# A change to a kernel

A Trainium2 kernel in raw Bass. Each change is traced through the code before it is run; then its result is given, and at the end why.

## The inputs

From the reference program:

~~~python
kernel_name = 'mk_sandwich_d1_jaxref_r8_8c529c'
~~~

The reference program's inputs, by name, type and shape:

~~~text
L0_attn_queries: float32 [8, 512, 128]
L0_attn_keys: float32 [1, 512, 128]
L0_attn_values: float32 [1, 512, 128]
L0_attn_Wq_w: float32 [128, 128]
L0_attn_Wq_b: float32 [128]
L0_attn_Wk_w: float32 [128, 128]
L0_attn_Wk_b: float32 [128]
L0_attn_Wv_w: float32 [128, 128]
L0_attn_Wv_b: float32 [128]
L0_ffn_in_proj_w: float32 [384, 128]
L0_ffn_in_proj_b: float32 [384]
L0_ffn_out_proj_w: float32 [128, 128]
L0_ffn_out_proj_b: float32 [128]
L0_ffn_ln1_g: float32 [128]
L0_ffn_ln1_b: float32 [128]
L0_ffn_ln2_g: float32 [128]
L0_ffn_ln2_b: float32 [128]
L0_ffn_wg: float32 [128, 8]
L0_ffn_w1: float32 [8, 128, 512]
L0_ffn_b1: float32 [8, 512]
L0_ffn_w2: float32 [8, 512, 128]
L0_ffn_b2: float32 [8, 128]
~~~

## The kernel

This version passes the check below. Parts that the changes do not touch are left out, as marked.

~~~python
import math
import numpy as np
P = 128
D = 128
B = 8
S = 512
G = S // P
# ... lines 8 to 13 stand in the diff
QB = 4
NQ = NH * B // QB
TC = S // P
PARTS = 3
PRODUCTS = [(0, 0), (1, 0), (2, 0), (0, 1), (1, 1), (0, 2)]
# ... lines 19 to 24 left out
QPG = 2
# ... lines 26 to 30 left out
        self.engine, self.sem, self.passed, self.base, self.n = engine, sem, passed, 0, 0
    def done(self, ins):
        ins.then_inc(self.sem, 1)
        self.n += 1
        return ins
    def wait(self):
        if isinstance(self.base, int):
            self.engine.wait_ge(self.sem, self.base + self.n)
        else:
            hold(self.engine, self.sem, self.base + self.n, self.passed)
    def enter(self, i, per):
        self.fixed, self.per, self.base, self.n = self.base + self.n, per, i * per + (self.base + self.n), 0
    def leave(self, times):
        assert self.n == self.per, (self.n, self.per)
        self.base, self.n = self.fixed + times * self.per, 0
def build(nc, x, keys, values, wq, bq, wk, bk, wv, bv, win, bin_, wout, bout,
# ... lines 47 to 52 left out
    ADD, SUB, MUL, MAX = ALU.add, ALU.subtract, ALU.mult, ALU.max
    with ExitStack() as ctx:
        def sb(name, shape, dt=F32):
            return ctx.enter_context(nc.sbuf_tensor(name, shape, dt))
        def sem(name):
            return ctx.enter_context(nc.semaphore(name))
        q_dram = nc.dram_tensor("q_parts_dram", (PARTS, P, B * S), BF16, kind="Internal").ap()
        k_dram = nc.dram_tensor("k_rows_dram", (NH, KROWS, S), BF16, kind="Internal").ap()
        a_dram = nc.dram_tensor("attended_dram", (B, NH, DH + 1, S), F32, kind="Internal").ap()
        inv_dram = nc.dram_tensor("inverses_dram", (NH // G, S // D, B, D), F32, kind="Internal").ap()
        ps = ctx.enter_context(nc.psum_tensor("ps", [P, 8, 512], F32))
        X = sb("X", [P, G, B, D])
        XN = sb("XN", [P, G, B, D])
        w_in = sb("w_in", [P, 7, D])
        wT = sb("wT", [P, 7, D])
        bias_col = sb("bias_col", [P, 6])
        bv_row = sb("bv_row", [P, D])
        rows = sb("rows", [P, 5, D])
        wg_sb = sb("wg_sb", [P, E])
        w1T = sb("w1T", [P, 2, FC, D])
# ... lines 73 to 79 stand in the diff
        ident16 = sb("ident16", [P, P], BF16)
        upper = sb("upper", [P, P], BF16)
        all_ones = sb("all_ones", [P, P], BF16)
        same_row = sb("same_row", [P, P])
        first_e = sb("first_e", [P, T * E])
        first_t = sb("first_t", [P, T * E])
        space1, space2, space3 = sb("space1", [P, 4096]), sb("space2", [P, 6144]), sb("space3", [P, 4096])
        space4, space5, space6 = sb("space4", [P, 4096]), sb("space5", [P, 4096]), sb("space6", [P, 4096])
        space7, space8 = sb("space7", [P, 2048]), sb("space8", [P, 2048])
        def view(space, lo, dims, dt=F32, parts=P):
            n = int(np.prod(dims))
            words = n if dt == F32 else n // 2
            v = space[0:parts, lo:lo + words]
            if dt != F32:
                v = v.bitcast(dt)
            names = "abcd"[:len(dims)]
            if len(dims) == 1:
                return v
            return v.rearrange(f"p ({' '.join(names)}) -> p {' '.join(names)}", **dict(zip(names[1:], dims[1:])))
        featT = view(space1, 0, [B, S])
        INV = view(space1, 3072, [B, D])
        YT = view(space1, 0, [G, B, P])
        YT_tiles = view(space1, 0, [G, NT, B, 16])
        q_parts = view(space2, 0, [PARTS, B * S], BF16)
# ... lines 104 to 113 stand in the diff
        v_heads = view(space5, 2048, [TC, NH, 32])
        OT = view(space5, 0, [G, B, P])
        kv_in = view(space6, 0, [2, TC, D])
        kvT = view(space6, 1024, [2, S])
        k_rest = view(space6, 2048, [2, S])
        k_parts = view(space6, 3072, [PARTS, S], BF16)
# ... lines 120 to 128 stand in the diff
        den_sb = sb("den_sb", [P, D])
        st6p = sb("st6p", [P, B, 6])
# ... lines 131 to 139 left out
        st6 = sb("st6", [P, B, 6])
        small = sb("small", [P, 5, B])
        SC = sb("SC", [P, 2 * G, 16, B])
        PC = sb("PC", [P, 2 * G, 16, B])
        mx, sm2 = sb("mx", [P, 2 * G, 16]), sb("sm2", [P, 2 * G, 16])
# ... lines 145 to 163 stand in the diff
        s_ql = [sem(f"stack_loaded{j}") for j in range(4)]
        s_full, s_free = sem("rows_scored"), sem("rows_reduced")
        s_split, s_shift = sem("max_split"), sem("shift_loaded")
        s_sc, s_pr = sem("columns_scored"), sem("probs_ready")
        s_v = sem("v_head_ready")
        s_pv, s_pve = sem("pv_ready"), sem("pv_evacuated")
        s_ast = [sem("attended_stored0"), sem("attended_stored1")]
# ... lines 171 to 179 stand in the diff
        (s_ex, s_ext, s_et, s_av, s_ot) = (sem(n) for n in
            ("probs2_spread", "probs2_turned", "probs2T_copied", "attended2_ready", "attended2_copied"))
        (s_op, s_n3, s_y1, s_lg, s_oh, s_ge, s_cnt, s_gate) = (sem(n) for n in
            ("out_projected", "norm3_done", "y1_ready", "logits_ready", "expert_masks_ready", "gate_exp_done",
             "tokens_counted", "weights_ready"))
        (s_xp, s_we, s_moe, s_n4, s_aff, s_n5, s_y2, s_out) = (sem(n) for n in
# ... lines 186 to 196 stand in the diff
            mean, diff, var, inv = (small[:, j, :] for j in range(4))
            ch.done(dve.tensor_tensor(mean, me, mo, ADD))
            ch.done(dve.tensor_tensor(diff, me, mo, SUB))
            ch.done(dve.tensor_tensor(var, m2e, m2o, ADD))
            ch.wait()
            ch.done(dve.scalar_tensor_tensor(small[:, 4, :], diff, D / 4.0, diff, MUL, MUL))
            ch.done(dve.tensor_scalar(mean, mean, 0.5, None, MUL))
            ch.wait()
            ch.done(dve.tensor_tensor(var, var, small[:, 4, :], ADD))
            ch.wait()
            dve.tensor_scalar(var, var, 1.0 / D, EPS, MUL, ADD).then_inc(s_var, 1)
            dve.wait_ge(s_sd, k + 1)
# ... lines 209 to 216 stand in the diff
            act.activation(small[:, 2, :], small[:, 2, :], ACT.Sqrt).then_inc(s_sd, 1)
        def project_q(act, b):
# ... lines 219 to 232 stand in the diff
            sp.wait_ge(s_out, 16 * G)
        def pool_norm(pool, ch, src, dst):
# ... lines 235 to 266 left out
        def pool_input(pool, ch, g):
# ... lines 268 to 270 left out
            pool.tensor_tensor(XN[:, g], A[:, g], bcast(rows[:, 4, :], B), ADD).then_inc(s_r3, 1)
# ... lines 272 to 274 left out
        def dve_statistics(dve, ready, g, src):
            hold(dve, ready, g + 1, s_passed_dve)
            for b in range(B):
# ... lines 278 to 285 stand in the diff
                if not isinstance(g, int):
                    hold(pool, s_ext, 2 * q - 2, s_passed_pool)
                for h in range(NH2):
                    pool.tensor_tensor(
                        EX[:, half, 4 * h:4 * h + 4, :].rearrange("p t (m n) -> p t m n", n=16),
                        PC[:, q, 4 * h:4 * h + 4, :].rearrange("p t (m o) -> p t m o", o=1).broadcast_to([P, 4, B, 16]),
                        same_row[:].rearrange("p (o m n) -> p o m n", o=1, n=16).broadcast_to([P, 4, B, 16]),
# ... lines 293 to 305 stand in the diff
            with pool.Fori(0, G) as g:
                hold(pool, s_n3, g + 1, s_passed_pool)
# ... lines 308 to 310 left out
                pool.tensor_tensor(A[:, g], A[:, g], bcast(rows[:, 1, :], B), ADD).then_inc(s_y1, 1)
# ... lines 312 to 335 left out
        def back_end_pe(pe):
# ... lines 337 to 340 left out
            def project(g):
# ... lines 342 to 344 left out
                for j, first in ((3, 6), (4, 4)):
                    for half in range(2):
                        mm = pe.matmul(ps[:, first + half, :], wT[:, j, :], same(YT[:, g])[:, half * 512:half * 512 + 512],
                                       start=True, stop=True)
                    mm.then_inc(s_pj, 1)
                pe.wait_ge(s_qkv, 3 * g + 1)
                for t in range(NT):
                    mm = pe.matmul(ps[:, 6 + t // 4, (t % 4) * P:(t % 4 + 1) * P], YT[:, g, t, :],
# ... lines 353 to 386 stand in the diff
                    pe.wait_ge(s_msk, q)
                for t in range(4):
                    for h in range(NH2):
                        rows_h = slice(HD2 * h, HD2 * h + HD2)
# ... lines 391 to 401 stand in the diff
                if q + 1 < 2 * G:
                    scores2(q + 1)
                for pair in range(2):
# ... lines 405 to 407 left out
                    for k in range(8):
                        mm = pe.transpose(ps[:, 4 + 2 * pair + k // 4, (k % 4) * P:(k % 4 + 1) * P],
# ... lines 410 to 431 left out
            for g in range(G):
                pe.wait_ge(s_yt, 2 * G + 2 * g + 2)
                for b in range(B):
                    col = (g * B + b) * E
                    mm = pe.matmul(ps[:, 0, col:col + E], YT[:, g, b, :], wg_sb[:], start=True, stop=True)
            mm.then_inc(s_lg, 1)
# ... lines 438 to 444 stand in the diff
                    pe.wait_ge(s_gate, 1)
                if t >= 4:
                    pe.wait_ge(s_we, t - 3)
                for half in range(2):
                    pe.matmul(ps[:, bank + half, :], ones_stack[:], c_stack[:, half * 512:half * 512 + 512],
                              start=True, stop=False)
                    mm = pe.matmul(ps[:, bank + half, :], YT[:, t // B, t % B, :],
# ... lines 452 to 454 left out
        def back_end_act(act):
            def project(g):
                act.wait_ge(s_t, g + 1)
                for half in range(2):
                    act.copy(YT_tiles[:, g, :, 4 * half:4 * half + 4, :].rearrange("p t b n -> p b t n"),
                             ps[:, 4 + half, :].rearrange("p (b t n) -> p b t n", b=4, n=16)).then_inc(s_yt, 1)
                for j, dst, first in ((0, QF, 6), (1, KF, 4)):
                    act.wait_ge(s_pj, 3 * g + j + 1)
                    act.activation(same(dst[:, g % 2]), ps[:, first:first + 2, :].rearrange("p a b -> p (a b)"),
                                   ACT.Identity, bias=bias_col[:, 3 + j:4 + j]).then_inc(s_qkv, 1)
                act.wait_ge(s_pj, 3 * g + 3)
# ... lines 466 to 478 stand in the diff
                               ACT.Exp, scale=1.0 / math.sqrt(HD2)).then_inc(s_e2, 1)
            softmax_exp(0)
            for q in range(2 * G):
                g, half = q // QPG, q % QPG
# ... lines 483 to 498 left out
            for g in range(G):
                act.wait_ge(s_t, G + g + 1)
                for half in range(2):
                    act.copy(same(YT[:, g, 4 * half:4 * half + 4]), ps[:, 2 * g + half, :]).then_inc(s_yt, 1)
            act.wait_ge(s_oh, 1)
            act.activation(gexp[:], lsub[:], ACT.Exp).then_inc(s_ge, 1)
# ... lines 505 to 513 stand in the diff
                                  bcast(same_row[:], 16), MUL).then_inc(s_msk, 1)
                hold(dve, s_msk, q + 1, s_passed_dve)
                ch.done(dve.tensor_reduce(SC[:, q], SM[:].rearrange("p a (m n) -> p a m n", n=16), AX.X, ADD))
# ... lines 517 to 519 left out
                dve.tensor_tensor(SC[:, q], SC[:, q], mx[:, q].rearrange("p (a o) -> p a o", o=1).broadcast_to([P, 16, B]),
                                  SUB).then_inc(s_sub, 1)
            def normalise(q):
# ... lines 523 to 527 left out
                dve.tensor_tensor(PC[:, q], PC[:, q], sm2[:, q].rearrange("p (a o) -> p a o", o=1).broadcast_to([P, 16, B]),
                                  MUL).then_inc(s_soft, 1)
# ... lines 530 to 534 left out
            for g in range(G):
# ... lines 536 to 542 stand in the diff
            ch.done(dve.tensor_reduce(lmax[:], L, AX.X, MAX))
            ch.wait()
            ch.done(dve.tensor_tensor(lsub[:].rearrange("p (t e) -> p t e", e=E), L, over_e(lmax), SUB))
# ... lines 546 to 577 left out
            for t in range(T):
# ... lines 579 to 582 left out
                dve.tensor_tensor(SE[:, t % 4], ps[:, bank:bank + 2, :].rearrange("p a (e d) -> p (a e) d", d=D),
                                  weight[:, t * E:(t + 1) * E].rearrange("p (e o) -> p e o", o=1).broadcast_to([P, E, D]),
                                  MUL).then_inc(s_we, 1)
# ... lines 586 to 619 stand in the diff
                r = 0
                for n in (3, 2, 1):
                    src = q_dram[0:n, bass_ds(lo, DH), qs]
                    sp.dma_start(q_stack[r * DH:(r + n) * DH, buf, :], src).then_inc(s_ql[buf], 16)
                    r += n
                src = k_dram[bass_ds(head, 1), :, :].rearrange("o r t -> (o r) t")
                sp.dma_start(k_plain[0:KROWS, buf, :], src).then_inc(s_ql[buf], 16)
                sp.dma_start(k_shift[0:KROWS, buf, :], src).then_inc(s_ql[buf], 16)
# ... lines 628 to 634 left out
            def load_attended(g):
                for par in range(2):
                    sp.wait_ge(s_ast[par], 64 * 4 * (g + 1))
                for h in range(NH // G):
# ... lines 639 to 642 left out
                    sp.dma_start(den_sb[32 * h:32 * h + 32], den.rearrange("b h o (j f) -> (h o j) b f", f=D)).then_inc(s_dl, 16)
# ... lines 644 to 646 left out
            def load_inverses(g):
                sp.wait_ge(s_rs, 16 * (g + 1))
# ... lines 649 to 657 stand in the diff
                kappa = 4 * i + kk
                if not last or kk == 0:
                    if not (isinstance(i, int) and kappa == 0):
# ... lines 661 to 680 left out
            group(G - 1)
# ... lines 682 to 693 stand in the diff
            ch = Chain(pool, s_pc, s_passed_pool)
            ch.done(pool.memset(ident[:], 0.0))
# ... lines 696 to 701 left out
            ch.done(pool.affine_select(out=ident[:], in_=ident[:], compare_op=ALU.not_equal, fill=1.0, base=0,
                                       pattern=[[-1, P]], channel_multiplier=1))
            pool.affine_select(out=upper[:], in_=upper[:], compare_op=ALU.is_ge, fill=0.0, base=0,
# ... lines 705 to 714 stand in the diff
            pool.memset(q_stack, 0.0).then_inc(s_const, 1)
# ... lines 716 to 718 left out
            ch.done(pool.affine_select(out=k_shift[:], in_=k_shift[:], compare_op=ALU.is_gt, fill=-1.0, base=SHIFT_ROW,
                                       pattern=[[0, 4], [0, S]], channel_multiplier=-1))
# ... lines 721 to 724 left out
            def split_max(count, par):
# ... lines 726 to 732 left out
                ch.wait()
# ... lines 734 to 739 stand in the diff
            pool.memset(first_e[:].rearrange("p (t e) -> p t e", e=E)[:, :, 0:1], 0.0).then_inc(s_const, 1)
            pool.memset(first_t[:].rearrange("p (e t) -> p e t", t=T)[:, :, 0:1], 0.0).then_inc(s_const, 1)
            pool.wait_ge(s_vb, TC)
# ... lines 743 to 748 stand in the diff
                if kk % 2 == 0 and not (last and kk == 2):
                    if not (isinstance(i, int) and 4 * i + kk == 0):
                        hold(pool, s_pv, 4 * i + kk, s_passed_pool)
# ... lines 752 to 775 left out
        PV = 7
        @block.tensor
        def _(pe):
# ... lines 779 to 790 stand in the diff
            pe.matmul(ps[:, 4, :], wT[:, 1, :], kvT[:, 0, :], start=True, stop=True).then_inc(s_kp, 1)
            for c in range(TC):
# ... lines 793 to 809 stand in the diff
                for j in range(2):
                    lo = bb * S + (2 * pair + j) * P
                    mm = pe.matmul(ring(n)[:, j, :], q_stack[:, quad_buf, lo:lo + P], k_plain[:, quad_buf, :],
                                   start=True, stop=True)
                mm.then_inc(s_full, 1)
# ... lines 815 to 824 left out
            def multiply_v(par, head_par, tc):
                for bb in range(QB):
                    mm = pe.matmul(ps[32 * bb:32 * bb + 32, PV, :], v_head[:, head_par, tc, :],
                                   probs[:, par, bb, :], start=(tc == 0), stop=(tc == TC - 1))
                if tc == TC - 1:
                    mm.then_inc(s_pv, 1)
            pe.wait_ge(s_ql[0], 80)
            pe.wait_ge(s_qe, B)
            n = 0
            for bb in range(QB):
# ... lines 835 to 840 stand in the diff
                    score_rows(n, 1, bb, pair, n - 1)
                    n += 1
                if bb == 0:
                    turn_max(n, 0, n - 1, 1)
# ... lines 845 to 850 stand in the diff
                n0 = 17 + 9 * kk
# ... lines 852 to 888 left out
        def _(act):
            w_row = [wq, wk, wv]
            for j in range(3):
                act.dma_start(w_in[:, j, :], w_row[j]).then_inc(s_w, 16)
            act.dma_start(kv_in[:, 0], keys.rearrange("o (c p) f -> p (o c) f", p=P)).then_inc(s_kv, 16)
# ... lines 894 to 923 stand in the diff
                    act.activation(probs[:, par, bb, :], ps[:, col_bank((u + bb) % 64), :], ACT.Exp,
# ... lines 925 to 942 left out
            back_end_act(act)
# ... lines 944 to 952 stand in the diff
            ch.done(dve.tensor_tensor(k_rest[:, 1], k_rest[:, 0], k_parts[:, 0], SUB))
            ch.wait()
            ch.done(dve.tensor_copy(k_parts[:, 1], k_rest[:, 1]))
# ... lines 956 to 962 stand in the diff
            dve.wait_ge(s_vset, 2)
# ... lines 964 to 973 stand in the diff
                ch.wait()
# ... lines 975 to 980 stand in the diff
                dve.tensor_reduce(row_max[:, par, c:c + 2], ring(n), AX.X, MAX).then_inc(s_free, 1)
            def copy_turned(n, par, waits):
                dve.wait_ge(s_full, waits)
                src = ps[0:PARTS * QB * TC, 2 * (n % 2), 0:P // 2].bitcast(BF16)
                dve.tensor_copy(max_turned[:, par, :], src).then_inc(s_free, 1)
            n = 0
            for bb in range(QB):
# ... lines 988 to 993 stand in the diff
                    n += 1
# ... lines 995 to 1047 left out
~~~

## The check

Each version is built for the chip and then run in the instruction-level simulator with its race detector on. The run must end, and the outputs must be finite and agree with the reference within bounds. A version can fail by a data race, a semaphore race, a deadlock, NaN or inf, wrong values, a read of memory that it has not written, or a refusal by the build. The simulator fills memory that was never written with NaN and refuses most reads of bytes that still belong to an earlier tile.

## Change 1, to the kernel above

~~~diff
--- before.py
+++ after.py
@@ -8,6 +8,7 @@
 NH, DH = 16, 8
 NH2, HD2 = 4, 32
 E, FF = 8, 512
+E2 = E // 2
 FC = FF // P
 CAP = B * S // E
 T = G * B
@@ -73,7 +74,11 @@
         b1_sb = sb("b1_sb", [E, FF])
         b1T = sb("b1T", [P, FC, E])
         W = sb("W", [P, E, D])
-        c_parts = sb("c_parts", [1, PARTS, E * D], BF16)
+        cT = sb("cT", [P, E])
+        b2_sb = sb("b2_sb", [E, D])
+        c_row = sb("c_row", [E, D])
+        c_rest = sb("c_rest", [E, D])
+        c_parts = sb("c_parts", [E, PARTS, D], BF16)
         c_stack = sb("c_stack", [KPAD, E * D], BF16)
         ones_stack = sb("ones_stack", [KPAD, P], BF16)
         ident = sb("ident", [P, P])
@@ -104,10 +109,10 @@
         QF, KF, VT = (view(space2, k * 2 * B * P, [2, NT, P]) for k in range(3))
         SE = view(space2, 0, [4, E, D])
         q_stack = view(space3, 0, [4, QB * S], BF16, KPAD)
-        w1_sb = view(space3, 0, [E, FF])
         EX = view(space3, 0, [QPG, 16, P])
+        w1_sb = view(space4, 0, [E2, FF])
+        w2_sb = view(space4, E2 * FF, [E2, FC, D])
         probs = view(space4, 0, [2, QB, S])
-        w2_sb = view(space4, 0, [E, FC, D])
         ET = view(space4, 0, [QPG, 16, P])
         qf = view(space5, 0, [2, S])
         rest = view(space5, 1024, [2, S])
@@ -120,9 +125,6 @@
         A = view(space6, 0, [G, B, D])
         k_plain = view(space7, 0, [4, S], BF16, KPAD)
         k_shift = view(space7, 1024, [4, S], BF16, KPAD)
-        b2_sb = view(space7, 0, [E * D], F32, 1)
-        c_row = view(space7, 1024, [E * D], F32, 1)
-        c_rest = b2_sb
         SM = view(space8, 0, [16, P])
         lsub, gexp, eq, cum, place = (view(space8, k * T * E, [T * E]) for k in range(5))
         tot, incl = (view(space8, k * T * E, [E, B, G]) for k in (5, 6))
@@ -145,19 +147,20 @@
         lmax, gate = sb("lmax", [P, T]), sb("gate", [P, T])
         weight = sb("weight", [P, T * E])
         mask1 = sb("mask1", [P, T * E], BF16)
-        s_x = [sem(f"x_loaded{g}") for g in range(G)]
-        s_kv, s_w, s_b, s_w1, s_w2, s_bc = sem("kv_loaded"), sem("w_loaded"), sem("b_loaded"), sem("w1_loaded"), sem("w2_loaded"), sem("rows_loaded")
-        s_b2 = sem("b2_loaded")
+        s_x = [sem(f"x_loaded{u}") for u in range(4)]
+        s_kv, s_w, s_b, s_w1, s_w2, s_bc = (sem(n) for n in
+            ("kv_loaded", "w_loaded", "b_loaded", "w1_loaded", "w2_loaded", "bv_row_loaded"))
+        s_b1, s_b2, s_rows = sem("b1_loaded"), sem("b2_loaded"), sem("rows_loaded")
         s_passed_pool, s_passed_dve, s_passed_pe = sem("passed_pool"), sem("passed_dve"), sem("passed_pe")
         s_const = sem("constants_set")
-        s_pc, s_dc, s_ac = sem("pool_chain"), sem("dve_chain"), sem("act_chain")
+        s_pc, s_dc = sem("pool_chain"), sem("dve_chain")
         s_wt, s_wtc = sem("w_turned"), sem("wT_copied")
         s_kvt, s_kvtc = sem("kv_turned"), sem("kvT_copied")
         s_kp, s_kpe = sem("k_projected"), sem("k_evacuated")
         s_vp, s_vpe = sem("v_projected"), sem("v_evacuated")
         s_ks, s_kst = sem("k_split"), sem("k_stored")
         s_xn, s_xt, s_xtc = sem("x_normed"), sem("x_turned"), sem("xT_copied")
-        s_qp, s_qe, s_qs, s_qst = sem("q_projected"), sem("q_evacuated"), sem("q_split"), sem("q_stored")
+        s_qp, s_qe, s_qs, s_qst = sem("q_projected"), sem("q_evacuated"), sem("q_split"), [sem("q_stored0"), sem("q_stored1")]
         s_var, s_sd = sem("variance_ready"), sem("deviation_ready")
         s_vb = sem("v_biased")
         s_vset = sem("v_heads_set")
@@ -171,9 +174,10 @@
         (s_al, s_dl, s_rc, s_rs, s_rb, s_r1, s_st, s_r2, s_n2, s_r3) = (sem(n) for n in
             ("attended_loaded", "denominators_loaded", "inverses_ready", "inverses_stored", "inverses_loaded",
              "residual1_added", "statistics_ready", "residual2_added", "encoder_input_ready", "out_bias_added"))
-        (s_b1t, s_b1c, s_w1t, s_w1c, s_W, s_Wc) = (sem(n) for n in
+        (s_b1t, s_b1c, s_w1t, s_w1c, s_wu, s_Wc) = (sem(n) for n in
             ("b1_turned", "b1T_copied", "w1_turned", "w1T_copied", "w12_multiplied", "W_copied"))
-        (s_csum, s_csplit, s_cl) = (sem(n) for n in ("c_row_ready", "c_split", "c_loaded"))
+        (s_cT, s_ct, s_csum, s_csplit, s_cl) = (sem(n) for n in
+            ("cT_copied", "c_turned", "c_row_ready", "c_split", "c_loaded"))
         (s_t, s_yt, s_pj, s_qkv) = (sem(n) for n in ("tokens_turned", "tokensT_copied", "qkv_projected", "qkv_copied"))
         (s_s2, s_msk, s_sub, s_e2, s_soft) = (sem(n) for n in
             ("scores2_ready", "scores2_masked", "scores2_less_max", "exp2_done", "softmax2_done"))
@@ -186,11 +190,12 @@
             ("experts_done", "experts_weighed", "experts_summed", "norm4_done", "affine2_done", "norm5_done",
              "output_ready", "output_stored"))
         same = lambda t: t.rearrange("p a b -> p (a b)")
+        UNITS = [[(g, b) for g in gs for b in bs] for bs in (range(0, QB), range(QB, B)) for gs in (range(0, 2), range(2, 4))]
         x_tok = x.rearrange("b (g p) f -> g p b f", p=P)
         out_tok = out.rearrange("b (g p) f -> g p b f", p=P)
         def norm(dve, ch, k, src, dst):
             for b in range(B):
-                ins = dve.bn_stats(st6[:, b, :], src[:, b, :])
+                ins = dve.bn_stats(st6[:, b, :], src(b))
             ch.done(ins)
             ch.wait()
             me, m2e, mo, m2o = (st6[:, :, j] for j in (1, 2, 4, 5))
@@ -209,8 +214,10 @@
             ch.done(dve.reciprocal(inv, var))
             ch.wait()
             for b in range(B):
-                ins = dve.tensor_scalar(dst[:, b, :], src[:, b, :], small[:, 0, b:b + 1], small[:, 3, b:b + 1], SUB, MUL)
+                ins = dve.tensor_scalar(dst(b), src(b), small[:, 0, b:b + 1], small[:, 3, b:b + 1], SUB, MUL)
             return ins
+        def tiles(t, g):
+            return lambda b: t[:, g, b, :]
         NORM = 8
         def root(act, k):
             act.wait_ge(s_var, k + 1)
@@ -219,14 +226,60 @@
             act.wait_ge(s_qp, b + 1)
             if b >= 2:
                 act.wait_ge(s_qs, b - 1)
-            act.activation(qf[:, b % 2], ps[:, b, :], ACT.Relu, bias=bias_col[:, 0:1]).then_inc(s_ac, 1)
-            act.activation(q_parts[:, 0, b * S:(b + 1) * S], ps[:, b, :], ACT.Relu,
+            act.activation(qf[:, b % 2], ps[:, b % QB, :], ACT.Relu, bias=bias_col[:, 0:1])
+            act.activation(q_parts[:, 0, b * S:(b + 1) * S], ps[:, b % QB, :], ACT.Relu,
                            bias=bias_col[:, 0:1]).then_inc(s_qe, 1)
+        W1T_BANK, W_BANK, C_BANK = 6, 5, 4
+        def turn_b1(pe):
+            for c in range(FC):
+                mm = pe.transpose(ps[:, C_BANK, c * E:(c + 1) * E], b1_sb[:, c * P:(c + 1) * P], ident[0:E, 0:E])
+            mm.then_inc(s_b1t, 1)
+        def fold_weights(pe, r):
+            pe.wait_ge(s_w1, 16 * (r + 1))
+            pe.wait_ge(s_w2, 16 * (r + 1))
+            def turn_w1(e):
+                if e >= 2:
+                    pe.wait_ge(s_w1c, e - 1)
+                for c in range(FC):
+                    mm = pe.transpose(ps[:, W1T_BANK + e % 2, c * P:(c + 1) * P],
+                                      w1_sb[:, e % E2, c * P:(c + 1) * P], ident[:])
+                mm.then_inc(s_w1t, 1)
+            turn_w1(E2 * r)
+            pe.wait_ge(s_b1c, 1)
+            if r:
+                pe.wait_ge(s_Wc, r)
+            for j in range(E2):
+                e = E2 * r + j
+                if j + 1 < E2:
+                    turn_w1(e + 1)
+                for c in range(FC):
+                    pe.matmul(ps[:, C_BANK, 64 + e:64 + e + 1], w2_sb[:, j, c, :], b1T[:, c, e:e + 1],
+                              start=(c == 0), stop=(c == FC - 1))
+                pe.wait_ge(s_w1c, e + 1)
+                for c in range(FC):
+                    mm = pe.matmul(ps[:, W_BANK, j * D:(j + 1) * D], w1T[:, e % 2, c, :], w2_sb[:, j, c, :],
+                                   start=(c == 0), stop=(c == FC - 1))
+                mm.then_inc(s_wu, 1)
+        def turn_c(pe):
+            pe.wait_ge(s_cT, 1)
+            pe.transpose(ps[0:E, C_BANK, 128:128 + P], cT[:], ident[:]).then_inc(s_ct, 1)
+        def copy_weights(act, r):
+            if r == 0:
+                act.wait_ge(s_b1t, 1)
+                act.copy(b1T[:].rearrange("p c e -> p (c e)"), ps[:, C_BANK, 0:FC * E]).then_inc(s_b1c, 1)
+            for e in range(E2 * r, E2 * r + E2):
+                act.wait_ge(s_w1t, e + 1)
+                if e >= 2:
+                    act.wait_ge(s_wu, e - 1)
+                act.copy(w1T[:, e % 2], ps[:, W1T_BANK + e % 2, :]).then_inc(s_w1c, 1)
+        def copy_folded(act, r):
+            act.wait_ge(s_wu, E2 * (r + 1))
+            act.copy(W[:, E2 * r:E2 * r + E2].rearrange("p e d -> p (e d)"), ps[:, W_BANK, :]).then_inc(s_Wc, 1)
+            if r == 1:
+                act.copy(cT[:], ps[:, C_BANK, 64:64 + E]).then_inc(s_cT, 1)
         def bcast(row, k):
             return row.rearrange("p (o f) -> p o f", o=1).broadcast_to([P, k, D])
         def back_end_sp(sp):
-            sp.wait_ge(s_csplit, 1)
-            sp.dma_start(c_stack[0:PARTS, :], c_parts[0:1, :, :]).then_inc(s_cl, 16)
             for g in range(G):
                 sp.wait_ge(s_y2, g + 1)
                 sp.dma_start(out_tok[g], A[:, g]).then_inc(s_out, 16)
@@ -278,8 +331,6 @@
                 ins = dve.bn_stats(st6p[:, b, :], src[:, g, b, :])
             ins.then_inc(s_st, 1)
         def back_end_pool(pool, ch):
-            pool.wait_ge(s_W, 1)
-            pool.wait_ge(s_csum, 1)
             def spread(g, half):
                 q = QPG * g + half
                 hold(pool, s_soft, q + 1, s_passed_pool)
@@ -293,13 +344,6 @@
                         MUL).then_inc(s_ex, 1)
             for half in range(QPG):
                 spread(0, half)
-            ch.done(pool.tensor_copy(c_parts[:, 0], c_row))
-            ch.wait()
-            ch.done(pool.tensor_tensor(c_rest, c_row, c_parts[:, 0], SUB))
-            ch.wait()
-            ch.done(pool.tensor_copy(c_parts[:, 1], c_rest))
-            ch.wait()
-            pool.tensor_tensor(c_parts[:, 2], c_rest, c_parts[:, 1], SUB).then_inc(s_csplit, 1)
             with pool.Fori(1, G) as g:
                 for half in range(QPG):
                     spread(g, half)
@@ -353,34 +397,6 @@
                                    wT[:, 5, :], start=True, stop=True)
                 mm.then_inc(s_pj, 1)
                 pe.wait_ge(s_qkv, 3 * g + 3)
-            def weights():
-                for c in range(FC):
-                    mm = pe.transpose(ps[:, 6, c * E:(c + 1) * E], b1_sb[:, c * P:(c + 1) * P], ident[0:E, 0:E])
-                mm.then_inc(s_b1t, 1)
-                pe.wait_ge(s_w1, 16)
-                pe.wait_ge(s_w2, 16)
-                def turn_w1(e):
-                    if e >= 2:
-                        pe.wait_ge(s_w1c, e - 1)
-                    for c in range(FC):
-                        mm = pe.transpose(ps[:, e % 2, c * P:(c + 1) * P], w1_sb[:, e, c * P:(c + 1) * P], ident[:])
-                    mm.then_inc(s_w1t, 1)
-                turn_w1(0)
-                pe.wait_ge(s_b1c, 1)
-                for e in range(E):
-                    if e + 1 < E:
-                        turn_w1(e + 1)
-                    pe.wait_ge(s_w1c, e + 1)
-                    lo = (e % 4) * D
-                    for c in range(FC):
-                        pe.matmul(ps[:, 2 + e // 4, lo:lo + D], w1T[:, e % 2, c, :], w2_sb[:, e, c, :],
-                                  start=(c == 0), stop=(c == FC - 1))
-                    for c in range(FC):
-                        mm = pe.matmul(ps[0:1, 4 + e // 4, lo:lo + D], b1T[:, c, e:e + 1], w2_sb[:, e, c, :],
-                                       start=(c == 0), stop=(c == FC - 1))
-                mm.then_inc(s_W, 1)
-                pe.wait_ge(s_Wc, 1)
-                pe.wait_ge(s_csum, 1)
             def scores2(q):
                 g, half = q // QPG, q % QPG
                 if q >= 1:
@@ -391,11 +407,11 @@
                         mm = pe.matmul(ps[:, h, t * P:(t + 1) * P], QF[rows_h, g % 2, 4 * half + t, :],
                                        KF[rows_h, g % 2, 4 * half + t, :], start=True, stop=True)
                 mm.then_inc(s_s2, 1)
+            pe.wait_ge(s_rows, 16 * 6)
             pe.wait_ge(s_pve, NQ)
             pe.wait_ge(s_pr, NQ * 16)
             project(0)
             project(1)
-            weights()
             scores2(0)
             for q in range(2 * G):
                 g, half = q // QPG, q % QPG
@@ -438,7 +454,7 @@
             pe.wait_ge(s_oh, 1)
             pe.matmul(ps[:, 1, 0:T * E], upper[:], mask1[:], start=True, stop=True)
             pe.matmul(ps[:, 2, 0:T * E], all_ones[:], mask1[:], start=True, stop=True).then_inc(s_cnt, 1)
-            pe.wait_ge(s_cl, 16)
+            pe.wait_ge(s_cl, 16 * PARTS)
             for t in range(T):
                 bank = 2 * ((t + 2) % 4)
                 if t == 2:
@@ -466,13 +482,6 @@
                 act.copy(same(VT[:, g % 2]), ps[:, 6:8, :].rearrange("p a b -> p (a b)")).then_inc(s_qkv, 1)
             project(0)
             project(1)
-            act.wait_ge(s_b1t, 1)
-            act.copy(b1T[:].rearrange("p c e -> p (c e)"), ps[:, 6, 0:FC * E]).then_inc(s_b1c, 1)
-            for e in range(E):
-                act.wait_ge(s_w1t, e + 1)
-                act.copy(w1T[:, e % 2], ps[:, e % 2, :]).then_inc(s_w1c, 1)
-            act.wait_ge(s_W, 1)
-            act.copy(W[:].rearrange("p e d -> p (e d)"), ps[:, 2:4, :].rearrange("p a b -> p (a b)")).then_inc(s_Wc, 1)
             def softmax_exp(q):
                 act.wait_ge(s_sub, q + 1)
                 act.activation(PC[:, q].rearrange("p a b -> p (a b)"), SC[:, q].rearrange("p a b -> p (a b)"),
@@ -505,9 +514,6 @@
             with act.Fori(2 * G, 4 * G) as k:
                 root(act, k)
         def back_end_dve(dve, ch):
-            dve.wait_ge(s_W, 1)
-            dve.wait_ge(s_b2, 16)
-            dve.tensor_tensor(c_row, ps[0:1, 4:6, :].rearrange("p a b -> p (a b)"), b2_sb, ADD).then_inc(s_csum, 1)
             def compact(q):
                 hold(dve, s_s2, q + 1, s_passed_dve)
                 dve.tensor_tensor(SM[:], ps[:, 0:4, :].rearrange("p a (t f) -> p (a t) f", f=P),
@@ -536,7 +542,7 @@
                 dve.wait_ge(s_op, g + 1)
                 ch.done(dve.tensor_tensor(same(A[:, g]), ps[:, 2 * g:2 * g + 2, :].rearrange("p a b -> p (a b)"), same(XN[:, g]), ADD))
                 ch.wait()
-                norm(dve, ch, g + 1 * G, A[:, g], A[:, g]).then_inc(s_n3, 1)
+                norm(dve, ch, g + 1 * G, tiles(A, g), tiles(A, g)).then_inc(s_n3, 1)
             dve.wait_ge(s_lg, 1)
             L = ps[:, 0, 0:T * E].rearrange("p (t e) -> p t e", e=E)
             over_e = lambda v: v[:].rearrange("p (t o) -> p t o", o=1).broadcast_to([P, T, E])
@@ -586,34 +592,42 @@
             with dve.Fori(0, G) as g:
                 ch.enter(g, NORM)
                 dve.wait_ge(s_moe, B * g + B)
-                norm(dve, ch, g + 2 * G, A[:, g], A[:, g]).then_inc(s_n4, 1)
+                norm(dve, ch, g + 2 * G, tiles(A, g), tiles(A, g)).then_inc(s_n4, 1)
             ch.leave(G)
             with dve.Fori(0, G) as g:
                 ch.enter(g, NORM)
                 dve.wait_ge(s_aff, g + 1)
-                norm(dve, ch, g + 3 * G, A[:, g], A[:, g]).then_inc(s_n5, 1)
+                norm(dve, ch, g + 3 * G, tiles(A, g), tiles(A, g)).then_inc(s_n5, 1)
             ch.leave(G)
         block = ctx.enter_context(nc.Block())
         @block.sync
         def _(sp):
-            for g in range(G):
-                sp.dma_start(X[:, g], x_tok[g]).then_inc(s_x[g], 16)
-            sp.dma_start(bias_col[:, 0:1], bq.rearrange("(p o) -> p o", o=1)).then_inc(s_b, 16)
-            sp.dma_start(bias_col[:, 1:2], bk.rearrange("(p o) -> p o", o=1)).then_inc(s_b, 16)
-            sp.dma_start(bias_col[:, 2:3], bv.rearrange("(p o) -> p o", o=1)).then_inc(s_b, 16)
+            for u, unit in enumerate(UNITS):
+                for g, b in (unit[0], unit[QB]):
+                    sp.dma_start(X[:, g, b:b + QB], x_tok[g][:, b:b + QB]).then_inc(s_x[u], 16)
+            for j, row in enumerate((bq, bk, bv)):
+                sp.dma_start(bias_col[:, j:j + 1], row.rearrange("(p o) -> p o", o=1)).then_inc(s_b, 16)
+            sp.dma_start(bv_row[:], bv.rearrange("(o f) -> o f", o=1).broadcast_to([P, D])).then_inc(s_bc, 16)
+            def load_weights(r):
+                es = slice(E2 * r, E2 * r + E2)
+                sp.dma_start(w1_sb, w1[es].rearrange("e p f -> p e f")).then_inc(s_w1, 16)
+                sp.dma_start(w2_sb, w2[es].rearrange("e (c p) d -> p e c d", p=P)).then_inc(s_w2, 16)
+            sp.dma_start(b1_sb[:], b1).then_inc(s_b1, 16)
+            load_weights(0)
             for j in range(3):
                 sp.dma_start(bias_col[:, 3 + j:4 + j], bin_[j * P:(j + 1) * P].rearrange("(p o) -> p o", o=1)).then_inc(s_b, 16)
             sp.wait_ge(s_ks, 1)
             for r, (_, part) in enumerate(PRODUCTS):
                 sp.dma_start(k_dram[:, r * DH:(r + 1) * DH, :].rearrange("h d t -> h d t"),
                              k_parts[:, part, :]).then_inc(s_kst, 16)
-            for half in range(2):
+            sp.dma_start(b2_sb[:], b2).then_inc(s_b2, 16)
+            for j, r in enumerate((ln1g, ln1b, ln2g, ln2b, bout)):
+                sp.dma_start(rows[:, j, :], r.rearrange("(o f) -> o f", o=1).broadcast_to([P, D])).then_inc(s_rows, 16)
+            sp.dma_start(wg_sb[:], wg).then_inc(s_rows, 16)
+            def store_q(half):
                 sp.wait_ge(s_qs, QB * (half + 1))
                 cols = slice(half * QB * S, (half + 1) * QB * S)
-                sp.dma_start(q_dram[:, :, cols].rearrange("r p s -> p r s"), q_parts[:, :, cols]).then_inc(s_qst, 16)
-            sp.wait_ge(s_kst, 16 * len(PRODUCTS))
-            sp.wait_ge(s_qst, 32)
-            sp.wait_ge(s_qp, B)
+                sp.dma_start(q_dram[:, :, cols].rearrange("r p s -> p r s"), q_parts[:, :, cols]).then_inc(s_qst[half], 16)
             def load_stack(head, half, buf):
                 lo = head * DH
                 qs = slice(half * QB * S, (half + 1) * QB * S)
@@ -649,9 +663,21 @@
                 for h in range(NH // G):
                     src = inv_dram[h:h + 1].rearrange("o j b f -> o j (b f)").broadcast_to([DH, S // D, B * D])
                     sp.dma_start(same(INV[32 * h:32 * h + 32]), src).then_inc(s_rb, 16)
+            store_q(0)
+            sp.wait_ge(s_kst, 16 * len(PRODUCTS))
             sp.wait_ge(s_const, 8)
-            for kappa in range(3):
-                load_stack(kappa // 2, kappa % 2, kappa)
+            sp.wait_ge(s_qst[0], 16)
+            load_stack(0, 0, 0)
+            load_stack(1, 0, 2)
+            store_q(1)
+            sp.wait_ge(s_wu, E2)
+            load_weights(1)
+            sp.wait_ge(s_qst[1], 16)
+            load_stack(0, 1, 1)
+            sp.wait_ge(s_csplit, 1)
+            for r in range(PARTS):
+                sp.dma_start(c_stack[r:r + 1, :].rearrange("o (e d) -> o e d", d=D),
+                             c_parts[:, r:r + 1, :].rearrange("e o d -> e (o d)")).then_inc(s_cl, 16)
             sp.wait_ge(s_free, 8 + 3)
             load_shift(0, 0)
             def slot(i, kk, last):
@@ -682,12 +708,8 @@
             sp.wait_ge(s_pve, NQ)
             store_attended(NH - 1, 1, 1)
             load_attended(G - 1)
-            sp.dma_start(w1_sb, w1.rearrange("e p f -> p e f")).then_inc(s_w1, 16)
             store_inverses(G - 1)
             load_inverses(G - 1)
-            sp.wait_ge(s_pv, NQ)
-            sp.dma_start(w2_sb, w2.rearrange("e (c p) d -> p e c d", p=P)).then_inc(s_w2, 16)
-            sp.dma_start(b2_sb, b2.rearrange("(o e) d -> o (e d)", o=1)).then_inc(s_b2, 16)
             back_end_sp(sp)
         @block.gpsimd
         def _(pool):
@@ -705,10 +727,6 @@
                                pattern=[[1, P]], channel_multiplier=-1).then_inc(s_const, 1)
             ch.wait()
             pool.tensor_copy(ident16[:], ident[:]).then_inc(s_const, 1)
-            for m in range(-7, 8):
-                ch.done(pool.affine_select(out=same_row[:], in_=same_row[:], compare_op=ALU.not_equal, fill=1.0,
-                                           base=16 * m, pattern=[[-1, P]], channel_multiplier=1))
-                ch.wait()
             pool.memset(v_heads[:], 0.0).then_inc(s_vset, 1)
             pool.wait_ge(s_vset, 1)
             pool.memset(v_heads[:, :, :, DH:DH + 1], 1.0).then_inc(s_vset, 1)
@@ -734,6 +752,10 @@
                 pool.tensor_tensor(parts[:, 2], r, parts[:, 1], SUB).then_inc(s_split, 1)
             def pick_v(head, par):
                 pool.tensor_copy(v_head[:, par], v_heads[:, :, head, :]).then_inc(s_v, 1)
+            for m in range(-7, 8):
+                ch.done(pool.affine_select(out=same_row[:], in_=same_row[:], compare_op=ALU.not_equal, fill=1.0,
+                                           base=16 * m, pattern=[[-1, P]], channel_multiplier=1))
+                ch.wait()
             ch.done(pool.memset(first_e[:], 1.0))
             ch.done(pool.memset(first_t[:], 1.0))
             ch.wait()
@@ -743,6 +765,15 @@
             pool.wait_ge(s_vset, 2)
             pick_v(0, 0)
             split_max(8, 0)
+            pool.wait_ge(s_rows, 16 * 6)
+            pool.wait_ge(s_csum, 1)
+            ch.done(pool.tensor_copy(c_parts[:, 0], c_row[:]))
+            ch.wait()
+            ch.done(pool.tensor_tensor(c_rest[:], c_row[:], c_parts[:, 0], SUB))
+            ch.wait()
+            ch.done(pool.tensor_copy(c_parts[:, 1], c_rest[:]))
+            ch.wait()
+            pool.tensor_tensor(c_parts[:, 2], c_rest[:], c_parts[:, 1], SUB).then_inc(s_csplit, 1)
             def slot(i, kk, last):
                 if not last or kk < 3:
                     split_max(36 * i + 9 * (kk + 1) + 8, (kk + 1) % 2)
@@ -779,12 +810,12 @@
             pe.wait_ge(s_const, 4)
             pe.wait_ge(s_w, 16 * 5)
             for j in range(7):
-                mm = pe.transpose(ps[:, j // 4, (j % 4) * P:(j % 4 + 1) * P], w_in[:, j, :], ident[:])
+                mm = pe.transpose(ps[:, 4 + j // 4, (j % 4) * P:(j % 4 + 1) * P], w_in[:, j, :], ident[:])
             mm.then_inc(s_wt, 1)
             pe.wait_ge(s_kv, 32)
             for a in range(2):
                 for c in range(TC):
-                    mm = pe.transpose(ps[:, 2 + a, c * P:(c + 1) * P], kv_in[:, a, c, :], ident[:])
+                    mm = pe.transpose(ps[:, 6 + a, c * P:(c + 1) * P], kv_in[:, a, c, :], ident[:])
             mm.then_inc(s_kvt, 1)
             pe.wait_ge(s_wtc, 1)
             pe.wait_ge(s_kvtc, 1)
@@ -793,17 +824,27 @@
                 mm = pe.matmul(ps[:, 5, c * P:(c + 1) * P], kvT[:, 1, c * P:(c + 1) * P], wT[:, 2, :],
                                start=True, stop=True)
             mm.then_inc(s_vp, 1)
-            for g in range(G):
-                pe.wait_ge(s_xn, g + 1)
-                if g == 0:
-                    pe.wait_ge(s_kpe, 1)
-                    pe.wait_ge(s_vpe, 1)
-                for b in range(B):
-                    mm = pe.transpose(ps[:, b, g * P:(g + 1) * P], XN[:, g, b, :], ident[:])
+            def turn_unit(u):
+                pe.wait_ge(s_xn, u + 1)
+                for g, b in UNITS[u]:
+                    mm = pe.transpose(ps[:, b % QB, g * P:(g + 1) * P], XN[:, g, b, :], ident[:])
                 mm.then_inc(s_xt, 1)
-            for b in range(B):
-                pe.wait_ge(s_xtc, b + 1)
-                pe.matmul(ps[:, b, :], wT[:, 0, :], featT[:, b, :], start=True, stop=True).then_inc(s_qp, 1)
+            def project_half(half):
+                for b in range(QB * half, QB * half + QB):
+                    pe.wait_ge(s_xtc, b + 1)
+                    pe.matmul(ps[:, b % QB, :], wT[:, 0, :], featT[:, b, :], start=True, stop=True).then_inc(s_qp, 1)
+            turn_unit(0)
+            turn_unit(1)
+            project_half(0)
+            pe.wait_ge(s_kpe, 1)
+            pe.wait_ge(s_vpe, 1)
+            pe.wait_ge(s_b1, 16)
+            turn_b1(pe)
+            fold_weights(pe, 0)
+            pe.wait_ge(s_qe, QB)
+            turn_unit(2)
+            turn_unit(3)
+            project_half(1)
             def score_rows(n, quad_buf, bb, pair, waits):
                 if waits is not None:
                     pe.wait_ge(s_free, waits)
@@ -835,6 +876,8 @@
                 for pair in range(2):
                     score_rows(n, 0, bb, pair, n - 1 if n >= 2 else None)
                     n += 1
+            fold_weights(pe, 1)
+            turn_c(pe)
             pe.wait_ge(s_ql[1], 80)
             for bb in range(QB):
                 for pair in range(2):
@@ -845,6 +888,8 @@
                     n += 1
             assert n == 17
             pe.wait_ge(s_shift, 16)
+            pe.wait_ge(s_Wc, 2)
+            pe.wait_ge(s_csum, 1)
             for bb in range(QB):
                 score_columns(bb, 0, 0, bb, None if bb < 3 else 1)
             def slot(i, kk, last):
@@ -894,30 +939,32 @@
             act.dma_start(kv_in[:, 1], values.rearrange("o (c p) f -> p (o c) f", p=P)).then_inc(s_kv, 16)
             act.dma_start(w_in[:, 3:6, :], win.rearrange("(j p) f -> p j f", p=P)).then_inc(s_w, 16)
             act.dma_start(w_in[:, 6, :], wout).then_inc(s_w, 16)
-            act.dma_start(bv_row[:], bv.rearrange("(o f) -> o f", o=1).broadcast_to([P, D])).then_inc(s_bc, 16)
-            for j, r in enumerate((ln1g, ln1b, ln2g, ln2b, bout)):
-                act.dma_start(rows[:, j, :], r.rearrange("(o f) -> o f", o=1).broadcast_to([P, D])).then_inc(s_bc, 16)
-            act.dma_start(wg_sb[:], wg).then_inc(s_bc, 16)
-            act.dma_start(b1_sb[:], b1).then_inc(s_bc, 16)
             root(act, 0)
-            root(act, 1)
             act.wait_ge(s_wt, 1)
             act.copy(wT[:].rearrange("p j f -> p (j f)"),
-                     ps[:, 0:2, :].rearrange("p a b -> p (a b)")[:, 0:7 * P]).then_inc(s_wtc, 1)
+                     ps[:, 4:6, :].rearrange("p a b -> p (a b)")[:, 0:7 * P]).then_inc(s_wtc, 1)
             act.wait_ge(s_kvt, 1)
-            act.copy(kvT, ps[:, 2:4, :]).then_inc(s_kvtc, 1)
-            act.wait_ge(s_b, 96)
+            act.copy(kvT, ps[:, 6:8, :]).then_inc(s_kvtc, 1)
+            root(act, 1)
+            act.wait_ge(s_b, 16 * 3)
             act.wait_ge(s_kp, 1)
             act.activation(k_rest[:, 0], ps[:, 4, :], ACT.Relu, bias=bias_col[:, 1:2]).then_inc(s_kpe, 1)
+            def project_half(half):
+                act.wait_ge(s_xt, 2 * (half + 1))
+                for b in range(QB * half, QB * half + QB):
+                    act.copy(featT[:, b], ps[:, b % QB, :]).then_inc(s_xtc, 1)
+                    if b % QB:
+                        project_q(act, b - 1)
+                project_q(act, QB * half + QB - 1)
+            project_half(0)
+            copy_weights(act, 0)
             root(act, 2)
+            copy_folded(act, 0)
             root(act, 3)
-            for b in range(B):
-                if b == 0:
-                    act.wait_ge(s_xt, G)
-                act.copy(featT[:, b], ps[:, b, :]).then_inc(s_xtc, 1)
-                if b >= 1:
-                    project_q(act, b - 1)
-            project_q(act, B - 1)
+            project_half(1)
+            copy_weights(act, 1)
+            copy_folded(act, 1)
+            act.wait_ge(s_b, 16 * 6)
             def exps(par, tc, u, waits):
                 for bb in range(QB):
                     act.wait_ge(s_sc, waits + bb + 1)
@@ -944,9 +991,12 @@
         @block.vector
         def _(dve):
             ch = Chain(dve, s_dc, s_passed_dve)
-            for g in range(2):
-                dve.wait_ge(s_x[g], 16)
-                norm(dve, ch, g, X[:, g], XN[:, g]).then_inc(s_xn, 1)
+            def norm_unit(u):
+                dve.wait_ge(s_x[u], 32)
+                at = lambda t: lambda j: t[:, UNITS[u][j][0], UNITS[u][j][1], :]
+                norm(dve, ch, u, at(X), at(XN)).then_inc(s_xn, 1)
+            norm_unit(0)
+            norm_unit(1)
             dve.wait_ge(s_kpe, 1)
             ch.done(dve.tensor_copy(k_parts[:, 0], k_rest[:, 0]))
             ch.wait()
@@ -956,7 +1006,7 @@
             ch.wait()
             dve.tensor_tensor(k_parts[:, 2], k_rest[:, 1], k_parts[:, 1], SUB).then_inc(s_ks, 1)
             dve.wait_ge(s_vp, 1)
-            dve.wait_ge(s_bc, 16 * 8)
+            dve.wait_ge(s_bc, 16)
             dve.tensor_tensor(v_tmp[:], ps[:, 5, :].rearrange("p (c f) -> p c f", c=TC),
                               bv_row[:].rearrange("p (o f) -> p o f", o=1).broadcast_to([P, TC, D]), ADD).then_inc(s_vpe, 1)
             dve.wait_ge(s_vpe, 1)
@@ -964,10 +1014,7 @@
             for c in range(TC):
                 dve.tensor_scalar(v_heads[:, c, :, 0:DH], v_tmp[:, c, :].rearrange("p (h d) -> p h d", d=DH),
                                   0.0, None, MAX).then_inc(s_vb, 1)
-            for g in range(2, G):
-                dve.wait_ge(s_x[g], 16)
-                norm(dve, ch, g, X[:, g], XN[:, g]).then_inc(s_xn, 1)
-            for b in range(B):
+            def split_q(b):
                 cols = slice(b * S, (b + 1) * S)
                 dve.wait_ge(s_qe, b + 1)
                 ch.done(dve.tensor_tensor(rest[:, b % 2], qf[:, b % 2], q_parts[:, 0, cols], SUB))
@@ -975,6 +1022,12 @@
                 ch.done(dve.tensor_copy(q_parts[:, 1, cols], rest[:, b % 2]))
                 ch.wait()
                 dve.tensor_tensor(q_parts[:, 2, cols], rest[:, b % 2], q_parts[:, 1, cols], SUB).then_inc(s_qs, 1)
+            norm_unit(2)
+            for b in range(QB):
+                split_q(b)
+            norm_unit(3)
+            for b in range(QB, B):
+                split_q(b)
             def reduce_rows(n, par, bb, pair, waits):
                 dve.wait_ge(s_full, waits)
                 c = bb * TC + 2 * pair
@@ -988,6 +1041,9 @@
                 for pair in range(2):
                     reduce_rows(n, 0, bb, pair, n + 1)
                     n += 1
+            dve.wait_ge(s_ct, 1)
+            dve.wait_ge(s_b2, 16)
+            dve.tensor_tensor(c_row[:], ps[0:E, C_BANK, 128:128 + P], b2_sb[:], ADD).then_inc(s_csum, 1)
             for bb in range(QB):
                 for pair in range(2):
                     reduce_rows(n, 1, bb, pair, n + 1)
~~~

### Trace

1. The diff, in order.
 - E2 = 4 is added.
 - New tensors cT, b2_sb, c_row and c_rest; c_parts becomes [E, PARTS, D].
 - w1_sb and w2_sb become half-size views in space4. The space7 views of b2 and c are dropped.
 - s_x is split by unit and s_qst by half. New: s_b1, s_rows, s_wu, s_cT, s_ct. s_ac and s_W go.
 - UNITS is added, and norm takes functions for its tiles.
 - project_q reads bank b % QB, and the s_ac increment goes.
 - fold_weights, turn_c, copy_weights and copy_folded replace the late weights() block, in banks 4 to 7.
 - Back-end blocks are removed on SP, Pool, PE, ACT and DVE.
 - SP loads, stores and stacks are reordered. Pool moves same_row and c_parts.
 - The PE, ACT and DVE front ends are reordered by units and halves.

2. Space4. w1_sb takes words 0 to 2047 (4 × 512) and w2_sb takes 2048 to 4095 (4 × 4 × 128). probs covers the same 4096 words. Can an exp write probs while a weight is still read? ACT runs `copy_folded(act, 1)` before any exps, and that waits for s_wu >= 8. The w2 matmuls precede the eighth s_wu increment on PE, and the Trainium skill's TensorE page says matmuls complete in program order. The second load waits for s_wu >= 4, after the last read of round 0. Both reuses are ordered.

3. Units. UNITS[0] is g 0 and 1 with b 0..3; UNITS[1] is g 2 and 3 with b 0..3; UNITS[2] and UNITS[3] repeat this for b 4..7. unit[0] = (0, 0) and unit[QB] = (1, 0), so two DMAs load all eight tiles of unit 0. `dve.wait_ge(s_x[u], 32)` asks for the full count of both. Indices agree.

4. PSUM early. wT turns use banks 4 and 5, kv turns use banks 6 and 7. PE waits for s_wtc and s_kvtc before it writes banks 4 and 5 with the projections. Units 0 and 1 fill banks 0..3, column blocks g = 0..3. ACT copies featT from bank b and increments s_xtc; PE's matmul into bank b waits for s_xtc >= b + 1. turn_unit(2) waits for s_qe >= 4, so the second half's overwrite follows the first half's reads.

5. Folding. turn_b1 writes bank 4 after s_kpe and s_vpe. The c matmuls into bank 4 wait for s_b1c. Each start=True group of four finishes before the next group in bank 4 opens, so clearing the bank's bits harms no open sum. W1T bank 6 + e % 2 is reused after s_w1c >= e - 1, and w1T[e % 2] after s_wu >= e - 1. Bank 5 in round 1 waits for s_Wc >= 1. The column scores wait for s_Wc >= 2 and s_csum >= 1. These agree.

6. The c path. turn_c puts [8, 128] into bank 4, DVE adds b2_sb under s_ct and s_b2, Pool splits it under s_csum, and SP stores three rows under s_csplit. The destination [1, 8, 128] against source [8, 128] has equal element order and count. PE waits for 16 × 3 on s_cl. Closed.

7. Order of the engines in the front end. ACT runs `root(act, 0)`, the wT and kvT copies, `root(act, 1)`, the k activation, `project_half(0)`, `copy_weights(act, 0)`, then `root(act, 2)`. DVE runs `norm_unit(0)`, `norm_unit(1)`, the k split, the v bias and relu, then `norm_unit(2)`, and only then `split_q(b)` for b = 0..3. Does ACT's project_half(0) need anything from split_q? Its trips are:
 - b = 0: waits for s_xt >= 2, copies featT[0].
 - b = 1: copies featT[1], then project_q(0), with no s_qs wait. s_qe becomes 1.
 - b = 2: copies featT[2], then project_q(1), again with no wait. s_qe becomes 2.
 - b = 3: copies featT[3], then project_q(2). There `if b >= 2: act.wait_ge(s_qs, b - 1)` asks for s_qs >= 1.

8. Who raises s_qs? Only the last line of split_q, `.then_inc(s_qs, 1)`, on DVE. The first call is split_q(0), queued after norm_unit(2). Can norm_unit(2) end without ACT? It calls norm with k = 2, which increments s_var to 3 and then executes `dve.wait_ge(s_sd, k + 1)`, that is s_sd >= 3. s_sd is raised by root, once per call, after `act.wait_ge(s_var, k + 1)`. By then ACT has run root 0 and root 1, so s_sd is 2. The third increment is in root(act, 2), behind project_half(0) in ACT's own program.

9. Does any third party break it? PE has issued its matmul for b = 3 once s_xtc reached 4, and can go on to folding, but it touches neither s_qs nor s_sd. Pool and SP raise neither. SP in store_q(0) waits for s_qs >= 4. ACT stands at s_qs >= 1, with the value 0; DVE stands at s_sd >= 3, with the value 2. Each waits for an instruction queued behind the other's wait. The Trainium skill's PSUM page says the ScalarE and VectorE queues are strict FIFO, so root(act, 2) cannot pass the blocked wait.

10. Did the former order meet the same cycle? There ACT issued root 2 and root 3 before the first project_q, and DVE finished all four norms before its first split. The change moved ACT's root(2) behind project_half(0) while DVE still has norm_unit(2) ahead of its first split.

11. Remaining places. `load_stack(1, 0, 2)` reads only the first half of q, which s_qst[0] covers. load_weights(1) would need store_q(1) and s_wu >= 4. The moved same_row selects keep a wait after each trip. These come after the stop in step 9.

12. Forecast. Space4 reuse, banks and the c path close on their waits. The cycle between ACT at `act.wait_ge(s_qs, 1)` and DVE at `dve.wait_ge(s_sd, 3)` rests on fixed program order and constant thresholds, so it is met on every schedule and before any output exists. The run should stop in a deadlock.

Verdict before the run: it deadlocks (chance of passing: 3 in 100).

### Result

The version failed with a semaphore race.

~~~text
SemaphoreRace: Activation (I-4197) waits for semaphore $106 b_loaded >= 48, which can be met by SP (I-60) (incremented it to 16), SP (I-61) (incremented it to 32), SP (I-62) (incremented it to 48) and also by SP (I-67) (incremented it to 64), SP (I-68) (incremented it to 80), SP (I-69) (incremented it to 96): on hardware the wait may pass after either.
~~~

## Trying a fix

ACT's `act.wait_ge(s_b, 16 * 3)` is meant to count the three DMAs of bq, bk and bv, SP I-60 to I-62 in the message. The three bin_ DMAs, I-67 to I-69, raise the same b_loaded with no wait before them, so they are ordered neither after those three nor after the wait. Some of their increments can make up 48 while a needed bias is missing. The change set this off by lowering ACT's 96 to 48. Separate semaphores cure it; restoring 96 would undo the early start.

Behind it stands the deadlock of steps 7 to 9: project_q(2) needs split_q(0), queued behind norm_unit(2), which needs root(act, 2), queued behind project_half(0). Splitting the first half before norm_unit(2) opens the cycle and leaves ACT's order alone.

~~~diff
--- before.py
+++ after.py
@@ -152,4 +152,5 @@
             ("kv_loaded", "w_loaded", "b_loaded", "w1_loaded", "w2_loaded", "bv_row_loaded"))
         s_b1, s_b2, s_rows = sem("b1_loaded"), sem("b2_loaded"), sem("rows_loaded")
+        s_bin = sem("in_bias_loaded")
         s_passed_pool, s_passed_dve, s_passed_pe = sem("passed_pool"), sem("passed_dve"), sem("passed_pe")
         s_const = sem("constants_set")
@@ -616,5 +617,5 @@
             load_weights(0)
             for j in range(3):
-                sp.dma_start(bias_col[:, 3 + j:4 + j], bin_[j * P:(j + 1) * P].rearrange("(p o) -> p o", o=1)).then_inc(s_b, 16)
+                sp.dma_start(bias_col[:, 3 + j:4 + j], bin_[j * P:(j + 1) * P].rearrange("(p o) -> p o", o=1)).then_inc(s_bin, 16)
             sp.wait_ge(s_ks, 1)
             for r, (_, part) in enumerate(PRODUCTS):
@@ -965,5 +966,5 @@
             copy_weights(act, 1)
             copy_folded(act, 1)
-            act.wait_ge(s_b, 16 * 6)
+            act.wait_ge(s_bin, 16 * 3)
             def exps(par, tc, u, waits):
                 for bb in range(QB):
@@ -1023,7 +1024,7 @@
                 ch.wait()
                 dve.tensor_tensor(q_parts[:, 2, cols], rest[:, b % 2], q_parts[:, 1, cols], SUB).then_inc(s_qs, 1)
-            norm_unit(2)
             for b in range(QB):
                 split_q(b)
+            norm_unit(2)
             norm_unit(3)
             for b in range(QB, B):
~~~

Each bias semaphore now has three increments of 16 and one wait for all 48, so no foreign increment can satisfy it. split_q(0) to split_q(3) need only ACT's first half; then root 2 and root 3 meet norm_unit(2) and norm_unit(3), while PE's folding needs nothing more from DVE. One semaphore is added. The remaining risk is a third fault in the reordered stack loads or in the left-out lines, which the stopped run did not reach. Chance of passing: 77 in 100.

The patched version passed the check.

The run confirms that the patched version passes; it was not run on a chip. The two repairs, in four hunks, were tested together, so the reorder on DVE, and the deadlock it removes, are not proven by a run of their own. The patch cures the race: 48 is now the whole of `s_b`. It gives up `norm_unit(2)` ahead of the first half's splits. Moving `root(act, 2)` ahead of `project_q(2)` would also open the cycle.

## Why change 1 failed

A wait for part of a DMA semaphore's total is safe if the uncounted increments are ordered after the wait or after the counted ones. The Trainium skill's DMA page shows why issue order gives neither: engines finish independently, and another DMA's early completions can fill the count. A chip could run the k activation with `bias_col[:, 1:2]` not fully landed. Formerly the wait asked for the whole total.

The trace in hindsight. No step visited `s_b`. Step 1 leaves it out, and step 7 lists ACT's front end without `act.wait_ge(s_b, 16 * 3)`. Counting the DMAs that raise `s_b` (two `.then_inc(s_b, 16)` lines, each in a loop of three) against that wait would have shown the fault. Step 3 did that count for `s_x`, where 32 is the full total, and did not repeat it here.

Steps 7 to 10 found a second fault that the code supports, though no run shows it.

Step 12 forecast that deadlock, yet ACT reaches the `s_b` wait before `project_half(0)`, so the race is met earlier. The last sentence of step 11 does not hold for the `same_row` selects: in the lines shown, Pool runs them with no wait on the cycle of step 9.

To carry over. When a wait on a DMA semaphore asks for less than its total, list every DMA that raises it and ask whether each increment that is not counted is ordered after the wait or after the counted ones; do so before ranking a hang that stands further on in the same queue.
